# A change to a kernel

A Trainium2 kernel in raw Bass. Each change is traced through the code before it is run; then its result is given, and at the end why.

## The inputs

From the reference program:

~~~python
kernel_name = 'mk_gnn_resnorm_d4_gnn_r8_260f5a'
~~~

The reference program's inputs, by name, type and shape:

~~~text
x: float32 [1250, 512]
src: int32 [21250]
dst: int32 [21250]
edge_attr_4: float32 [21250, 4]
edge_attr_8: float32 [21250, 8]
L0_gnn_W_gat: float32 [512, 512]
L0_gnn_att_src: float32 [8, 64]
L0_gnn_att_dst: float32 [8, 64]
L0_gnn_gat_bias: float32 [512]
L0_gnn_bn_gamma: float32 [512]
L0_gnn_bn_beta: float32 [512]
L0_gnn_W_skip: float32 [512, 512]
L0_gnn_b_skip: float32 [512]
L1_gnn_W_up0: float32 [128, 128]
L1_gnn_W_up1: float32 [128, 128]
L1_gnn_W_mlp1: float32 [8, 64]
L1_gnn_W_mlp2: float32 [64, 64]
L1_gnn_W_mlp3: float32 [64, 64]
L1_gnn_W_mlp4: float32 [64, 512]
L1_gnn_W_out0: float32 [256, 128]
L1_gnn_W_out1: float32 [256, 128]
L2_gnn_W: float32 [512, 512]
L2_gnn_a: float32 [1024, 1]
L2_gnn_base_w: float32 [512, 512]
L2_gnn_spline_w: float32 [512, 512, 8]
L3_gnn_w: float32 [512, 1024]
~~~

## The kernel

This version passes the check below. Parts that the changes do not touch are left out, as marked.

~~~python
import numpy as np
import concourse.bass as bass
from concourse import mybir
from contextlib import ExitStack
N, D, E = 1250, 512, 21250
H, C = 8, 64
MUL, HID = 128, 64
NP, NB = 125, 10
KT = D // 128
EC = E // NP
GT = 4
GS = GT * 128
G = (E + NB * (GS - 1)) // GS
G += G % 2
RW = 16
R_DL, R_SRCF, R_SRCI, R_Y, R_F = 0, 1, 2, 4, 8
NEG = -1.0e30
SLOPE = 0.2
EPS = 1e-5
# ... lines 20 to 25 stand in the diff
SILU2 = 1.679177
WR = 5
DB = 32
NDB = -(-N // DB)
TP = 2 * GT
NT = G * GT
LEAD = 2
HALF = N // 2 + 1
SPAN = 2 * HALF
NBK = 2 * NB
NPAIR = NT // 2
WP = 4
SKIP0 = 3
NQ = 4
NDG = G // 2
DGB = 4
NSM = 17
AHEAD = 3
assert NB % WR == 0 and G % 4 == 0
HB = NB // 2
assert E + NDB * 127 <= NT * 128 and G % 4 == 0
assert NP * NB == N and NP * EC == E and ROUNDS * SB == EC and ROUNDS % 2 == 1
class Chain:
    def __init__(self, eng, sem):
        self.eng, self.sem, self.n, self.i, self.per, self.at = eng, sem, 0, None, 0, 0
    def link(self, ins):
        ins.then_inc(self.sem, 1)
        self.at += 1
        if self.i is None:
            self.n, self.at = self.n + self.at, 0
            self.eng.wait_ge(self.sem, self.n)
        else:
            self.eng.wait_ge(self.sem, self.i * self.per + (self.n + self.at))
    def trail(self, ins):
        ins.then_inc(self.sem, 1)
        self.at += 1
        self.eng.wait_ge(self.sem, (0 if self.i is None else self.i * self.per) + (self.n + self.at - 1))
    def enter(self, i, per):
        self.i, self.per, self.at = i, per, 0
    def leave(self, times):
        assert self.at == self.per, (self.at, self.per)
        self.n += times * self.per
        self.i, self.at = None, 0
def build(nc, a, out):
    f32, i32, u32 = mybir.dt.float32, mybir.dt.int32, mybir.dt.uint32
    f32r = mybir.dt.float32r
    bf16, f16, u16 = mybir.dt.bfloat16, mybir.dt.float16, mybir.dt.uint16
    ALU = mybir.AluOpType
    ACT = mybir.ActivationFunctionType
    X = mybir.AxisListType.X
    ctx = ExitStack()
    with ctx:
        def sb(name, shape, dt=f32):
            return ctx.enter_context(nc.sbuf_tensor(name, shape, dt))
        def dram(name, shape, dt=f32):
            return nc.dram_tensor(name, shape, dt, kind="Internal").ap()
        def sem(name):
            return ctx.enter_context(nc.semaphore(name))
        recs = dram("recs", (128 * NT, RW))
        as_rows = dram("as_rows", (2 * H, N))
        uv_rows = dram("uv_rows", (2 * H, N))
        den_rows = dram("den_rows", (H, N))
        rec_rows = dram("rec_rows", (H, N))
        h3_rows = dram("h3_rows", (G // 2, 128, GS))
        xup = dram("xup", (N, D))
        x_sb = sb("x_sb", [NP, NB, D])
        cnt_d = sb("cnt_d", [NP, NB * SPAN], u16)
# ... lines 93 to 105 left out
        iota_src = sb("iota_src", [128, N], f16)
        iota_dst = sb("iota_dst", [128, NP], f32)
        gblk = sb("gblk", [1, NPAIR // WP], i32)
        w32, gcol_k = sb("w32", [NBK, WP]), sb("gcol_k", [NBK, 1])
        epsc = sb("epsc", [128, 1])
        mv = sb("mv", [NP, NB, 2])
        bst = sb("bst", [NP, NB, 6])
        rstd = sb("rstd", [NP, NB])
        deg = sb("deg", [NP, NB])
        ARENA = 29550
        arena = sb("arena", [128, ARENA])
        def at(off, shape, dt=f32):
            size = int(np.prod(shape[1:]))
            words = size if dt in (f32, f32r, i32, u32) else (size + 1) // 2
            assert off + words <= ARENA
            v = arena[:shape[0], off:off + words]
            if dt != f32:
                v = v.bitcast(dt)
            if len(shape) == 3:
                v = v.rearrange("p (a b) -> p a b", a=shape[1])
            if len(shape) == 4:
                v = v.rearrange("p (a b c) -> p a b c", a=shape[1], b=shape[2])
            return v
        PS = ctx.enter_context(nc.psum_tensor("PS", [128, 8, 512], f32))
        o = [0]
        def nxt(shape, dt=f32):
            v = at(o[0], shape, dt)
            o[0] += int(np.prod(shape[1:]))
            return v
        srci, dsti = nxt([NP, EC], i32), nxt([NP, EC], i32)
        dstf, blk, posf = (nxt([NP, EC]) for _ in range(3))
        pos = nxt([NP, EC], u32)
        o[0] += 2 * NB * EC
        a4, a8, rec = nxt([NP, EC, 4]), nxt([NP, EC, 8]), nxt([NP, EC, RW])
        EMP = NT // 4
        tot, base = nxt([NP, NBK]), nxt([NP, NBK])
        ngi, ngf, gend, gbase = nxt([128, NBK], i32), nxt([128, NBK]), nxt([128, NBK]), nxt([128, NBK])
        ind_k = nxt([NBK, NPAIR])
        empty = nxt([128, EMP, RW])
        assert o[0] <= 12000
        b_rows = at(12000, [128, D])
        xT = at(13000, [128, KT, N])
        w_gat, w_skip = at(18000, [128, KT, D]), at(20048, [128, KT, D])
        att_d = at(22096, [128, KT, 2 * H])
        wgT = at(26000, [128, KT, D])
        h_sb = at(23120, [NP, NB, D])
        wa = sb("wa", [128, KT, 32])
        rows4 = cnt_s[:, 2:4, :].rearrange("p a n -> p (a n)").bitcast(f32)
        blk_i, dl_i = at(12520, [NP, EC], i32), at(12790, [NP, EC], i32)
        blk_e = at(12700, [NP, EC], f16)
        mask_e = cnt_s[:].rearrange("p b n -> p (b n)")[:, 0:NDB * EC].rearrange("p (b e) -> p b e", b=NDB)
        cum_e = cnt_d[:, 0:NDB * EC].bitcast(f16).rearrange("p (b e) -> p b e", b=NDB)
        val_e = at(1020, [NP, NDB, EC], u16)
        mask_k, cum_k, val_k = at(1020, [NP, NBK, EC], u16), at(2720, [NP, NBK, EC], f16), at(4420, [NP, NBK, EC], u16)
        id_k, half_k = blk_e, posf
        sc = sb("sc", [NP, NB, 2 * H])
        rows16 = cnt_s[0:2 * H, 0:2, :].rearrange("p a n -> p (a n)").bitcast(f32)
        mx1 = sb("mx1", [NP, NB])
        mxh = sb("mxh", [NP, H, NB])
        uv = sb("uv", [NP, NB, 2 * H])
        c8 = sb("c8", [NP, 2, NB])
        c2 = sb("c2", [NP, 2, NB])
        sc8 = sb("sc8", [NP, H, NB])
        sc2 = sb("sc2", [NP, H, NB])
        rden = sb("rden", [NP, NB])
        tile_i, lane_i = dsti, blk.bitcast(i32)
# ... lines 172 to 178 stand in the diff
        tile_oh = cnt_s[:].rearrange("p b n -> p (b n)")[:, 4 * N:4 * N + SBUFS * PR * 2 * NT].bitcast(f16)\
            .rearrange("p (a c t) -> p a c t", a=SBUFS * PR, t=2)
        srt_s, srt_d = sb("srt_s", [128, NT]), sb("srt_d", [128, NT], f16)
        oh_src = at(1020, [128, 2 * WP, 640], bf16)
        oh_dst = at(11000, [128, 2 * WP, 2 * NP], bf16).rearrange("p a (c t) -> p a c t", t=2)
        cnt_f = at(1020, [NP, 2, N])
        rec_sb = at(9300, [128, NDG, 2 * GT * RW])
        cnt_ev = at(28300, [NP, 3, HALF], u16)
        nomask = at(13000, [NP, NB, N], bf16)
        as_b = at(2000, [NP, 2, N])
        junk = at(4600, [NP, 2, N], bf16)
        uvrow_sb = at(28300, [2 * H, N])
        UV = at(0, [NP, 2, 2, N])
        wt = at(5000, [NP, WR, N])
        OT = at(13000, [128, KT, N])
        hs = at(19300, [NP, NB, 3 * C])
        rrow = at(21400, [128, N])
        drow = at(28300, [128, N])
        dcol = sb("dcol", [NP, 2, NB])
        rcol = sb("rcol", [NP, 2, NB])
        fT = at(5900, [128, 2, GS])
        hid1, hid2, hid3 = at(19300, [128, 4, GS]), at(21348, [128, 3, GS]), at(7600, [128, 3, GS])
        w_m1, w_m2, w_m3 = sb("w_m1", [128, 128]), sb("w_m2", [128, 128]), sb("w_m3", [128, 128])
        bnp = sb("bnp", [128, 3, KT])
        bst1 = sb("bst1", [128, KT, 5, 6])
        mv1 = sb("mv1", [128, KT, 2])
        scl1 = sb("scl1", [128, KT])
        shf1 = sb("shf1", [128, KT])
        acc = at(0, [128, NDB * 256])
        ring = at(10240, [128, 2 * GT, D])
        xT1 = at(14336, [128, KT, N])
        xup_st = at(19500, [NP, 2, D])
        prod = at(14336, [128, 4, 8 * MUL])
        sel4 = at(18944, [128, 4, 4 * DB])
        eq4 = at(19500, [128, 2, 4 * DB])
        h3 = at(23530, [128, 2, GS])
        w_up0, w_up1 = at(25504, [128, MUL]), at(25632, [128, MUL])
        w_m4 = at(25952, [128, 4 * MUL])
        w_o0, w_o1 = at(26464, [128, 2, MUL]), at(26720, [128, 2, MUL])
        msgT = at(10240, [128, 8, NDB * DB])
        gidx = sb("gidx", [128, 2, TP], u32)
        gslot = sb("gslot", [128, 2, TP * RW])
        P50 = at(0, [NP, NB, N])
        UV2 = at(12500, [NP, 2, N])
        t2, e2 = at(15000, [NP, 2, N]), at(17500, [NP, 2, N])
        wa2 = sb("wa2", [128, KT, 32])
        rows4b = at(0, [128, N])
        w_l2a, w_l2b = at(0, [128, 3, D]), at(7000, [128, D])
        w2T = at(9300, [128, KT, D])
        expw = sb("expw", [1, 1])
        a2r, a2 = sb("a2r", [2 * KT, 128]), sb("a2", [128, 2, KT])
        xT2 = at(20480, [128, KT, N])
        st_b = at(10800, [NP, N])
        nomask2 = at(12100, [NP, NB, N], bf16)
        junk2 = at(18800, [NP, 2, N], bf16)
        aggr = at(16600, [128, KT, N])
        rden2 = at(21700, [128, N])
        Psum = at(25500, [NP, N])
        aggT = at(0, [128, KT, N])
        basis = at(5000, [128, 2, KT * HB * NP])
        w_sp = at(12500, [128, 2, KT * D])
        sv, sa, sbb, sa2, sb2 = (at(o, [128, KT * HB * NP]) for o in (10000, 16600, 19100, 21600, 24100))
        cen = sb("cen", [128, NSPL])
        cslot = sb("cslot", [128, 2])
        w_l3 = at(0, [128, 2 * KT, D])
        cnt50 = at(4100, [NP, NB, N])
# ... lines 245 to 333 left out
        s_scattered0 = sem("s_scattered0")
# ... lines 335 to 340 left out
        s_lane_cp = sem("s_lane_cp")
# ... lines 342 to 443 left out
        def _(sp):
# ... lines 445 to 479 left out
            sp.wait_ge(s_scattered0, 16 * SB * (ROUNDS // 2 + 1))
            sp.wait_ge(s_scattered1, 16 * SB * (ROUNDS // 2))
# ... lines 482 to 542 left out
        def _(pool):
# ... lines 544 to 571 left out
            for c in range(EC):
# ... lines 573 to 587 left out
                pool.dma_start(dcol[:], den_rows[bass.ds(i * 2, 2), :].rearrange("h (p j) -> p h j", p=NP)).then_inc(s_den_io, 16)
                pool.wait_ge(s_rrow_ok, i + 1)
                pool.nop(nofuse=True)
                pool.dma_start(rec_rows[bass.ds(i * 2, 2), :].rearrange("h (p j) -> p h j", p=NP), rcol[:]).then_inc(s_den_io, 16)
                pool.wait_ge(s_den_io, i * 96 + 64)
                pool.wait_ge(s_norm_ok, i + 1)
                pool.nop(nofuse=True)
                for q in range(2):
                    pool.dma_start(rrow[q * C:(q + 1) * C, :], rec_rows[bass.ds(i * 2 + q, 1), :].to_broadcast([C, N]))\
                        .then_inc(s_den_io, 16)
            pool.wait_ge(s_gelu_ok, 1)
            pool.memset(acc, 0.0).then_inc(s_acc_zero, 1)
            for sl in range(2):
                pool.wait_ge(s_xup_out0 if sl == 0 else s_xup_out1, 16 * NB // 2)
            with pool.Fori(0, G // 4) as i:
                for par in range(2):
                    pool.wait_ge(s_gld_in0 if par == 0 else s_gld_in1, i * 16 + 16)
                    pool.nop(nofuse=True)
                    g3 = gld[:, par, :]
                    pool.wait_ge(s_sel_ok, i * (2 * TP) + (TP * par + TP))
                    pool.nop(nofuse=True)
                    pool.tensor_copy(gidx[:, par, :], g3.bitcast(u32).rearrange("p (t k) -> p t k", k=RW)[:, :, R_SRCI])
                    pool.tensor_copy(gslot[:, par, :], g3).then_inc(s_gidx_ok, 1)
                    pool.wait_ge(s_gidx_ok, i * 2 + (par + 1))
                    pool.nop(nofuse=True)
                    for m in range(TP):
                        if m % 2 == 0:
                            pool.wait_ge(s_prod_ok, i * (2 * TP) + (TP * par + m + 2))
                            pool.nop(nofuse=True)
                        pool.indirect_dma_start(out=ring[:, m, :], out_offset=None, in_=xup,
                                                in_offset=bass.IndirectOffsetOnAxis(gidx[:, par, m:m + 1], 0))\
                            .then_inc(s_gath[m], 16)
            pool.wait_ge(s_sp_free, 2 + 2 * (NSPL + 1))
            for k in range(NB):
                pool.tensor_copy(cnt50[:, k, :], cnt_s[:, k, :]).then_inc(s_p3_ok, 1)
        @block.tensor
        def _(pe):
            t = nc.tensor
            def transposes(src, ready, done, copied, banks, copied0=0):
                for b in range(NB):
                    if ready is not None:
                        pe.wait_ge(*ready(b))
                    if b >= 2:
                        pe.wait_ge(copied, copied0 + b - 1)
                    for k in range(KT):
                        ins = t.transpose(PS[:, banks[b % 2], k * 128:k * 128 + NP], src(b, k), ident[:NP, :NP])
                    ins.then_inc(done, 1)
            def node_product(lhs, rhs, nk, done, copied, banks, cols=D):
                for b in range(NB):
                    if b >= 2:
                        pe.wait_ge(copied, b - 1)
                    for k in range(nk):
                        ins = t.matmul(PS[:NP, banks[b % 2], 0:cols], lhs(b, k), rhs(k), start=(k == 0), stop=(k == nk - 1))
                    ins.then_inc(done, 1)
            def blk_of(v):
                return lambda b, k: v[:, k, b * NP:(b + 1) * NP]
            def uv_transposes(src, nr, done, b0):
                for b in range(NB):
                    ins = t.transpose(PS[:nr, b0 + b // 4, (b % 4) * NP:(b % 4 + 1) * NP], src[:, b, 0:nr], ident[:NP, :NP])
                ins.then_inc(done, 1)
            pe.wait_ge(s_consts, 1)
            pe.wait_ge(s_tot_ok, 1)
            t.matmul(PS[:NP, 1, 0:NDB], upper[:NP, :NP], tot_e[:], start=True, stop=True)
            t.matmul(PS[:, 1, 64:64 + NDB], ones[:NP, 0:128], tot_e[:], start=True, stop=True).then_inc(s_order_ps, 1)
            def count_order():
                pe.wait_ge(s_tot_ok, 2)
                t.matmul(PS[:NP, 0, 0:NBK], upper[:NP, :NP], tot, start=True, stop=True)
# ... lines 655 to 661 stand in the diff
                        ins = t.matmul(PS[:, q, 0:NT], lane[:, r, :, e], tile_oh[:, r, :, e],
                                       start=(j == 0 and n == 0), stop=(j == ROUNDS - 1 and n == SB - 1))
                ins.then_inc(s_order_ps, 1)
            def x_block(b):
                if b % HB == 0:
                    pe.wait_ge(s_x_in if b == 0 else s_x_in1, 16)
                if b >= 2:
                    pe.wait_ge(s_xt_cp, b - 1)
                for k in range(KT):
                    ins = t.transpose(PS[:, 4 + b % 2, k * 128:k * 128 + NP], x_sb[:, b, k * 128:(k + 1) * 128], ident[:NP, :NP])
                ins.then_inc(s_xt_ps, 1)
            def node_block(b, w, done, copied):
                if b >= 2:
                    pe.wait_ge(copied, b - 1)
                for k in range(KT):
                    ins = t.matmul(PS[:NP, 6 + b % 2, :], xT[:, k, b * NP:(b + 1) * NP], w[:, k, :], start=(k == 0), stop=(k == KT - 1))
                ins.then_inc(done, 1)
            def quad_rows(w, xt, q, bank, done):
                n0, n1 = q * 512, min(N, (q + 1) * 512)
                for k in range(KT):
                    ins = t.matmul(PS[32 * k:32 * k + 32, bank, 0:n1 - n0], w[:, k, :], xt[:, k, n0:n1], start=True, stop=True,
                                   tile_position=(0, 32 * k))
                ins.then_inc(done, 1)
            def row_part(q):
                if q == 2:
                    pe.wait_ge(s_r4_cp, 2)
                pe.wait_ge(s_r4_cp, q + 1)
                n0, n1 = q * 512, min(N, (q + 1) * 512)
                t.matmul(PS[:2 * H, 2 + q % 2, 0:n1 - n0], sel_r[:NP], rows4[:, n0:n1], start=True, stop=True).then_inc(s_rows_ps, 1)
            def w_transposed(c):
                if c >= 2:
                    pe.wait_ge(s_wa_cp, c - 1)
                for k in range(KT):
                    ins = t.transpose(PS[:, 2 + c % 2, k * 128:(k + 1) * 128], w_gat[:, k, c * 128:(c + 1) * 128], ident[:])
                ins.then_inc(s_wt_ps, 1)
            def gat_block(b):
                pe.wait_ge(s_xt_cp, b + 1)
                node_block(b, w_gat, s_h_ps, s_h_cp)
            for b in range(NB):
                x_block(b)
            pe.wait_ge(s_w0_in, 16 * (1 + 2 * H))
            for b in range(HB):
                gat_block(b)
            for c in range(KT):
                w_transposed(c)
            pe.wait_ge(s_wa_cp, KT)
            for m in range(KT):
                for c in range(KT):
                    ins = t.matmul(PS[:, 2, m * 2 * H:(m + 1) * 2 * H], wgT[:, c, m * 128:(m + 1) * 128], att_d[:, c, :],
                                   start=(c == 0), stop=(c == KT - 1))
            ins.then_inc(s_wt_ps, 1)
            gat_block(HB)
            count_order()
            for b in range(HB + 1, NB - 2):
                gat_block(b)
            pe.wait_ge(s_order_cp, 2)
            t.matmul(PS[:NDB, 3, 0:1], gbase_e[0:1, :], ones[0:1, 0:1], start=True, stop=True)
            t.matmul(PS[:NBK, 3, 8:9], gbase[0:1, :], ones[0:1, 0:1], start=True, stop=True).then_inc(s_gc_ps, 1)
            for j in range(ROUNDS):
                sort_batch(j)
                if j in (3, 8):
                    gat_block(NB - 2 + j // 8)
                if j == ROUNDS - 4:
                    pe.wait_ge(s_wa_cp, KT + 1)
                    pe.wait_ge(s_gc_cp, 1)
                    quad_rows(wa, xT, 0, 2, s_r4_ps)
                    quad_rows(wa, xT, 1, 3, s_r4_ps)
                if j == ROUNDS - 3:
                    pe.wait_ge(s_r4_cp, 1)
                    quad_rows(wa, xT, 2, 2, s_r4_ps)
                if j == ROUNDS - 2:
# ... lines 733 to 1065 left out
                for k in range(NB):
                    if b == 0:
                        pe.wait_ge(s_p3_ok, k + 1)
                    ins = t.matmul(PS[:NP, b % 2, :], cnt50[:, k, b * NP:(b + 1) * NP], z_sb[:, k, :],
                                   start=(k == 0), stop=(k == NB - 1))
                ins.then_inc(s_y3_ps, 1)
        @block.scalar
        def _(act):
            A = nc.scalar.activation
            act.dma_start(x_sb[:, 0:HB, :], a["x"].rearrange("(b p) n -> p b n", p=NP)[:, 0:HB, :]).then_inc(s_x_in, 16)
            act.dma_start(w_gat, kview(a["L0_gnn_W_gat"])).then_inc(s_w0_in, 16)
            def ln_sqrt(layer, b):
                act.wait_ge(s_ln_var, (layer - 1) * NB + b + 1)
                A(rstd[:, b:b + 1], mv[:, b, 1:2], ACT.Sqrt, bias=epsc[:NP, :]).then_inc(s_ln_sd, 1)
            def evac_T(dst, done, copied, banks, layer=0, then=None):
                if layer:
                    ln_sqrt(layer, 0)
                for b in range(NB):
                    if layer and b + 1 < NB:
                        ln_sqrt(layer, b + 1)
                    act.wait_ge(done, b + 1)
                    A(dst[:, :, b * NP:(b + 1) * NP],
                      PS[:, banks[b % 2], :].rearrange("p (k n) -> p k n", k=KT)[:, :, 0:NP], ACT.Copy).then_inc(copied, 1)
                    if then and b >= 1:
                        then(b - 1)
                if then:
                    then(NB - 1)
            def evac_uv(dst, nr, b0, ok, done):
                act.wait_ge(done, 1)
                for q in range(3):
                    n0, n1 = q * 4 * NP, min(N, (q + 1) * 4 * NP)
                    ins = A(dst[:, n0:n1], PS[:nr, b0 + q, 0:n1 - n0], ACT.Copy)
                ins.then_inc(ok, 1)
            def scale_lanes(j):
                act.wait_ge(s_lane_ok, j + 1)
                if j >= SBUFS:
                    act.wait_ge(s_order_ps, 3 + j - SBUFS)
                for n in range(SB):
                    r, e, c = (j % SBUFS) * PR + n // 2, n % 2, j * SB + n
                    ins = A(lane_dl[:, r, :, e], lane_oh[:, r, :, e], ACT.Copy, scale=dl1[:, c:c + 1])
                ins.then_inc(s_lane_cp, 1)
            def gat_out(b):
                act.wait_ge(s_h_ps, b + 1)
                A(h_sb[:, b, :], PS[:NP, 6 + b % 2, :], ACT.Copy).then_inc(s_h_cp, 1)
            def w_transposed(c):
                act.wait_ge(s_wt_ps, c + 1)
                A(wgT[:, c, :], PS[:, 2 + c % 2, :], ACT.Copy).then_inc(s_wa_cp, 1)
            for b in range(NB):
                act.wait_ge(s_xt_ps, b + 1)
                A(xT[:, :, b * NP:(b + 1) * NP],
                  PS[:, 4 + b % 2, :].rearrange("p (k n) -> p k n", k=KT)[:, :, 0:NP], ACT.Copy).then_inc(s_xt_cp, 1)
            for b in range(HB):
                gat_out(b)
            for c in range(KT):
                w_transposed(c)
            act.wait_ge(s_wt_ps, KT + 1)
            act.wait_ge(s_const0, 1)
            A(wa[:, :, 0:2 * H], PS[:, 2, 0:KT * 2 * H].rearrange("p (k n) -> p k n", k=KT), ACT.Copy).then_inc(s_wa_cp, 1)
            for b in range(HB, NB - 2):
                gat_out(b)
            def quad_out(q, bank):
                n0, n1 = q * 512, min(N, (q + 1) * 512)
                act.wait_ge(s_r4_ps, q + 1)
                A(rows4[:, n0:n1], PS[:NP, bank, 0:n1 - n0], ACT.Copy).then_inc(s_r4_cp, 1)
            def rows_out(q):
                n0, n1 = q * 512, min(N, (q + 1) * 512)
# ... lines 1132 to 1138 stand in the diff
                    quad_out(0, 2)
                    quad_out(1, 3)
                if j == ROUNDS - 2:
                    quad_out(2, 2)
                if j == ROUNDS - 1:
                    rows_out(0)
                    rows_out(1)
            rows_out(2)
            act.wait_ge(s_order_cp, 4)
            def counts_out(n):
                act.wait_ge(s_cnt_ps, n + 1)
                if n >= 3:
                    act.wait_ge(s_cnt_flushed, n - 2)
                psv = PS[:NP, 2 * (n % 3):2 * (n % 3) + 2, :].rearrange("p a n -> p (a n)")[:, 0:HALF]
                A(cnt_ev[:, n % 3, :], psv, ACT.Copy).then_inc(s_cnt_left, 1)
            def skip_out(b):
                act.wait_ge(s_skip_ps, b + 1)
                A(x_sb[:, b, :], PS[:NP, 6 + b % 2, :], ACT.Copy).then_inc(s_skip_cp, 1)
            for n in range(NPAIR):
                counts_out(n)
                if n == 1:
                    act.wait_ge(s_cols_ps, 1)
                    A(sc[:].rearrange("p b n -> p (b n)"), PS[:NP, 6, 0:NB * 2 * H], ACT.Copy).then_inc(s_cols_cp, 1)
                b, part = (n - SKIP0) // (2 * (KT + 1)), (n - SKIP0) % (2 * (KT + 1))
                if part == 2 * KT + 1 and 0 <= b < NB:
                    skip_out(b)
            act.wait_ge(s_rows_out, 16)
            for b in range(NB):
                act.wait_ge(s_cntt_ps, b + 1)
                for q in range(3):
                    j0, j1 = 4 * q, min(NB, 4 * q + 4)
                    ins = A(cnt_s[:, j0:j1, b * NP:(b + 1) * NP],
                            PS[:NP, 3 * (b % 2) + q, 0:(j1 - j0) * NP].rearrange("p (j n) -> p j n", n=NP), ACT.Copy)
                ins.then_inc(s_cnts_cp, 1)
            act.wait_ge(s_scattered0, 16 * SB * (ROUNDS // 2 + 1))
            act.wait_ge(s_scattered1, 16 * SB * (ROUNDS // 2))
            recs_by_lane = recs.rearrange("(p d t) k -> p d (t k)", p=128, t=2 * GT)
            act.dma_start(rec_sb[:, 0:2 * DGB, :], recs_by_lane[:, 0:2 * DGB, :]).then_inc(s_recs_clear, 16)
            act.dma_start(rec_sb[:, 2 * DGB:, :], recs_by_lane[:, 2 * DGB:, :]).then_inc(s_rec_ld1, 16)
            sc0 = 8.0 ** -0.5
            sc1 = SILU2 * float(HID) ** -0.5
            def feat_in(blk):
                act.wait_ge(s_ft_ps, blk + 1)
                if blk >= 2:
                    act.wait_ge(s_mlp_ps, mm_no[1, (blk - 2) * 4 + 3])
                w = width(blk) * 128
                A(fT[:, blk % 2, 0:w], PS[:, 6, 0:w], ACT.Copy).then_inc(s_ft_cp, 1)
            def silu1(n):
                w = width(n // 4) * 128
                act.wait_ge(s_mlp_ps, max(mm_no[1, n], mm_no[2, n - 4] if n >= 4 else 0))
                A(hid1[:, n % 4, 0:w], PS[:, n % 4, 0:w], ACT.Silu, scale=sc0).then_inc(s_hid_ok, 1)
            def silu2(n):
                w = width(n // 4) * 128
                act.wait_ge(s_mlp_ps, max(mm_no[2, n], mm_no[3, n - 3] if n >= 3 else 0))
                A(hid2[:, n % 3, 0:w], PS[:, mlp_bank(2, n), 0:w], ACT.Silu, scale=sc1).then_inc(s_hid_ok, 1)
            def silu3(n):
                w = width(n // 4) * 128
                act.wait_ge(s_mlp_ps, mm_no[3, n])
                if n >= 3:
                    act.wait_ge(s_h3_out[n % 3], 16 * (n // 3))
                A(hid3[:, n % 3, 0:w], PS[:, mlp_bank(3, n), 0:w], ACT.Silu, scale=sc1).then_inc(s_hid_ok, 1)
            def hidden_out(n):
                act.wait_ge(s_hid_ok, silu_no[3, n])
                d0, nd = n // 4 * DGB, width(n // 4)
                act.dma_start(h3_rows[d0:d0 + nd, :, n % 4 * 128:(n % 4 + 1) * 128].rearrange("d p n -> p d n"),
                              hid3[:, n % 3, 0:nd * 128].rearrange("p (d n) -> p d n", d=nd)).then_inc(s_h3_out[n % 3], 16)
# ... lines 1205 to 1369 left out
        def _(dve):
# ... lines 1371 to 1386 left out
            v.tensor_copy(tot_e[:, 0:1], cum_e[:, 0, EC - 1:EC])
            v.tensor_tensor(tot_e[:, 1:NDB], cum_e[:, 1:NDB, EC - 1], cum_e[:, 0:NDB - 1, EC - 1], ALU.subtract).then_inc(s_tot_ok, 1)
            dve.wait_ge(s_rec_in, 48)
            v.tensor_copy(rec[:, :, R_DL], dl_i)
            v.tensor_copy(rec[:, :, R_SRCF], srci)
            v.tensor_copy(rec[:, :, R_SRCI].bitcast(i32), srci)
            v.memset(rec[:, :, 3], 0.0)
            v.tensor_copy(rec[:, :, R_Y:R_Y + 4], a4)
            link(v.tensor_copy(rec[:, :, R_F:R_F + 8], a8))
            dve.wait_ge(s_order_ps, 1)
            link(v.tensor_scalar(ngi_e[:], PS[:, 1, 64:64 + NDB], 127.0, None, ALU.add))
            link(v.tensor_scalar(ngi_e[:], ngi_e[:], 7, None, ALU.arith_shift_right))
            link(v.tensor_copy(ngf_e[:], ngi_e[:]))
            dve.wait_ge(s_consts, 1)
            link(v.tensor_tensor_scan(gend_e[:], ones[:, :NDB], ngf_e[:], 0.0, ALU.mult, ALU.add))
            link(v.tensor_tensor(gbase_e[:], gend_e[:], ngf_e[:], ALU.subtract))
            link(v.tensor_scalar(ngf_e[:], gbase_e[:], 128.0, -1.0, ALU.mult, ALU.add))
            link(v.tensor_tensor(ngf_e[:NP, 1:NDB], ngf_e[:NP, 1:NDB], cum_e[:, 0:NDB - 1, EC - 1], ALU.subtract))
            v.tensor_tensor(base_e[:], PS[:NP, 1, 0:NDB], ngf_e[:NP], ALU.add).then_inc(s_order_cp, 1)
            dve.wait_ge(s_order_cp, 1)
            for b in range(NDB):
                ins = v.scalar_tensor_tensor(val_e[:, b, :], cum_e[:, b, :], base_e[:, b:b + 1], mask_e[:, b, :], ALU.add, ALU.mult)
            link(ins)
            m = NDB
            while m > 1:
                hf = m // 2
                link(v.tensor_tensor(val_e[:, 0:hf, :], val_e[:, 0:hf, :], val_e[:, m - hf:m, :], ALU.add))
                m -= hf
            link(v.tensor_copy(pos.bitcast(i32), val_e[:, 0, :]))
            v.tensor_scalar(blk_i, pos.bitcast(i32), 127, None, ALU.bitwise_and)
            link(v.tensor_scalar(dl_i, pos.bitcast(i32), 7, None, ALU.arith_shift_right))
            link(v.tensor_scalar(blk_i, blk_i, float(NT), None, ALU.mult))
            v.tensor_tensor(pos.bitcast(i32), dl_i, blk_i, ALU.add).then_inc(s_rec_ok, 1)
            v.tensor_copy(dstf, dsti)
            v.tensor_scalar(half_k, rec[:, :, R_SRCF], float(HALF), None, ALU.is_ge)
            dve.wait_ge(s_rec_ok, 1)
            link(v.tensor_scalar(blk_i, dsti, 8388, 4194, ALU.mult, ALU.add))
            link(v.tensor_scalar(dl_i, blk_i, 20, None, ALU.arith_shift_right))
            link(v.tensor_copy(blk, dl_i))
            v.scalar_tensor_tensor(dl1, blk, float(-NP), dstf, ALU.mult, ALU.add)
            link(v.scalar_tensor_tensor(id_k, blk, 2.0, half_k, ALU.mult, ALU.add))
            v.tensor_scalar(dl1, dl1, 1.0, None, ALU.add)
            v.scalar_tensor_tensor(src_f, half_k, float(-HALF), rec[:, :, R_SRCF], ALU.mult, ALU.add)
            for b in range(NBK):
                ins = v.tensor_scalar(mask_k[:, b, :], id_k, float(b), None, ALU.is_equal)
            link(ins)
            link(v.tensor_tensor_scan(cum_k.rearrange("p b e -> p (b e)"), mask_k.rearrange("p b e -> p (b e)"),
                                      mask_k.rearrange("p b e -> p (b e)"), 0.0, ALU.add, ALU.max))
            v.tensor_copy(tot[:, 0:1], cum_k[:, 0, EC - 1:EC])
            v.tensor_tensor(tot[:, 1:NBK], cum_k[:, 1:NBK, EC - 1], cum_k[:, 0:NBK - 1, EC - 1], ALU.subtract).then_inc(s_tot_ok, 1)
            dve.wait_ge(s_order_ps, 2)
            link(v.tensor_scalar(ngi, PS[:, 0, 32:32 + NBK], 255.0, None, ALU.add))
            link(v.tensor_scalar(ngi, ngi, 8, None, ALU.arith_shift_right))
            link(v.tensor_copy(ngf, ngi))
            link(v.tensor_tensor_scan(gend, ones[:, :NBK], ngf, 0.0, ALU.mult, ALU.add))
            link(v.tensor_tensor(gbase, gend, ngf, ALU.subtract))
            link(v.tensor_scalar(ngf, gbase, 256.0, -1.0, ALU.mult, ALU.add))
            link(v.tensor_tensor(ngf[:NP, 1:NBK], ngf[:NP, 1:NBK], cum_k[:, 0:NBK - 1, EC - 1], ALU.subtract))
            v.tensor_tensor(base, PS[:NP, 0, 0:NBK], ngf[:NP], ALU.add).then_inc(s_order_cp, 1)
            dve.wait_ge(s_order_cp, 2)
            for b in range(NBK):
                ins = v.scalar_tensor_tensor(val_k[:, b, :], cum_k[:, b, :], base[:, b:b + 1], mask_k[:, b, :], ALU.add, ALU.mult)
            link(ins)
            m = NBK
            while m > 1:
                hf = m // 2
                link(v.tensor_tensor(val_k[:, 0:hf, :], val_k[:, 0:hf, :], val_k[:, m - hf:m, :], ALU.add))
                m -= hf
            link(v.tensor_copy(blk_i, val_k[:, 0, :]))
# ... lines 1456 to 1461 stand in the diff
            for j in range(ROUNDS):
                if j >= SBUFS:
                    dve.wait_ge(s_order_ps, 3 + j - SBUFS)
                rs = slice((j % SBUFS) * PR, (j % SBUFS + 1) * PR)
                def of_pairs(vals, width):
                    return vals[:, j * SB:(j + 1) * SB].rearrange("p (a t) -> p a t", t=2).unsqueeze(2)\
                        .to_broadcast([NP, PR, width, 2])
                def numbers(width):
                    return iota2[:NP, 0:2 * width].rearrange("p (c t) -> p c t", t=2).unsqueeze(1).to_broadcast([NP, PR, width, 2])
# ... lines 1471 to 1476 stand in the diff
                    if j == 8:
                        ins.then_inc(s_const0, 1)
                if j == 10:
                    dve.wait_ge(s_small_in, 16 * NSM)
                    for k in range(KT):
                        d = w_skip[:, k, k * 128:(k + 1) * 128]
                        v.tensor_tensor(d, d, ident[:], ALU.add)
                    dve.wait_ge(s_gc_ps, 1)
                    v.tensor_copy(gcol_k[:], PS[:NBK, 3, 8:9])
                    v.tensor_copy(gcol[:], PS[:NDB, 3, 0:1]).then_inc(s_gc_cp, 1)
            dve.wait_ge(s_gc_cp, 1)
            v.tensor_scalar(ind_k, iota_src[:NBK, 0:NPAIR], gcol_k[:, 0:1], None, ALU.is_ge)
            v.tensor_scalar(ind[:].rearrange("p i m -> p (i m)"), iota_src[:NDB, 0:NT], gcol[:, 0:1], None, ALU.is_ge).then_inc(s_ind_ok, 1)
            dve.wait_ge(s_const0, 2)
            dve.wait_ge(s_gc_ps, 2)
            v.tensor_scalar(gpk[:].rearrange("p w i -> p (w i)"), PS[0:1, 7, 0:G], -float(1 + 64 + 64 ** 2 + 64 ** 3), None, ALU.add)\
                .then_inc(s_gc_cp, 1)
            v.tensor_scalar(gblk[:], PS[0:1, 7, G:G + NPAIR // WP], -float(1 + 32 + 32 ** 2 + 32 ** 3), None, ALU.add).then_inc(s_gc_cp, 1)
            dve.wait_ge(s_order_ps, ROUNDS + 2)
            v.tensor_copy(srt_s[:], PS[:, 0, 0:NT]).then_inc(s_order_cp, 1)
            v.tensor_scalar(srt_d[:], PS[:, 1, 0:NT], -1.0, None, ALU.add).then_inc(s_order_cp, 1)
            dve.wait_ge(s_gc_cp, 3)
            dve.wait_ge(s_order_cp, 4)
            def dst_onehots(w):
                if w >= 2:
                    dve.wait_ge(s_cnt_ps, WP * (w - 1))
                v.tensor_tensor(oh_dst[:, w % 2 * WP:(w % 2 + 1) * WP],
                                iota2[:, 0:2 * NP].rearrange("p (c t) -> p c t", t=2).unsqueeze(1).to_broadcast([128, WP, NP, 2]),
                                srt_d[:, 2 * WP * w:2 * WP * (w + 1)].rearrange("p (a t) -> p a t", t=2).unsqueeze(2)
                                .to_broadcast([128, WP, NP, 2]), ALU.is_equal).then_inc(s_oha_ok, 1)
            def src_onehots(n):
                if n >= WP:
                    dve.wait_ge(s_cnt_ps, n - WP + 1)
                for e in range(2):
                    ins = v.tensor_scalar(oh_src[:, 2 * (n % WP) + e, 0:HALF], iota_src[:, 0:HALF],
                                          srt_s[:, 2 * n + e:2 * n + e + 1], None, ALU.is_equal)
                ins.then_inc(s_oh_ok, 1)
            def flush_counts(n, word):
                dve.wait_ge(s_cnt_left, n + 1)
                if n >= 1:
                    dve.wait_ge(s_cnt_flushed, n)
                k = ((word >> (5 * (n % WP))) & 31).with_bounds(min_val=0, max_val=NBK - 1)
                dstv = cnt_d[:, bass.ds(k * HALF, HALF)]
                v.tensor_tensor(dstv, cnt_ev[:, n % 3, :], dstv, ALU.add).then_inc(s_cnt_flushed, 1)
            for n in range(NPAIR + 2):
                if n % WP == 0 and n < NPAIR:
                    dst_onehots(n // WP)
                if n < NPAIR:
                    src_onehots(n)
                if n >= 2:
                    if (n - 2) % WP == 0:
                        word = dve.value_load(gblk[0:1, (n - 2) // WP:(n - 2) // WP + 1], min_val=0, max_val=32 ** 4 - 1)
                    flush_counts(n - 2, word)
            dve.wait_ge(s_cnt_flushed, NPAIR)
            cd = cnt_d[:].rearrange("p (b n) -> p b n", n=SPAN)[:, :, 0:N]
            for b in range(NB):
                if b >= 2:
                    dve.wait_ge(s_cntt_ps, b - 1)
                v.tensor_copy(cnt_f[:, b % 2, :], cd[:, b, :]).then_inc(s_cntf_ok, 1)
            def make_mask(mk, cm, loops):
                link(v.tensor_scalar(mk, cm, 0.0, NEG, ALU.is_equal, ALU.mult))
                if loops:
                    for b in range(NB):
                        d = mk[:, b, b * NP:(b + 1) * NP]
                        ins = v.scalar_tensor_tensor(d, ident[:NP, :NP], 0.0, d, ALU.is_equal, ALU.mult)
                    link(ins)
# ... lines 1543 to 1567 left out
            def softmax_terms(nh, center, neigh, mxv, guard):
# ... lines 1569 to 1571 left out
                link(v.scalar_tensor_tensor(mt, mt, SLOPE, mt, ALU.mult, ALU.max))
                link(v.tensor_tensor(uv[:, :, 0:nh], center, mt3, ALU.subtract))
                link(v.scalar_tensor_tensor(uv[:, :, nh:2 * nh], center, SLOPE, mt3, ALU.mult, ALU.subtract))
                v.tensor_scalar(sc8[:, 0:nh, :], neigh, 1.0 - SLOPE, None, ALU.mult)
                link(v.tensor_scalar(sc2[:, 0:nh, :], neigh, SLOPE, None, ALU.mult))
# ... lines 1577 to 1588 left out
            def p_tile(dst, e, cm, ok):
                v.scalar_tensor_tensor(dst, e, 1.0, cm, ALU.min, ALU.mult).then_inc(ok, 1)
# ... lines 1591 to 1604 left out
            def normalise(i):
                o_i = OT[:, bass.ds(i, 1), :].rearrange("p a n -> p (a n)")
                v.tensor_tensor(o_i, o_i, rrow, ALU.mult).then_inc(s_norm_ok, 1)
# ... lines 1608 to 1652 left out
            link(v.tensor_tensor(scl1[:], scl1[:], bnp[:, 1, :], ALU.mult))
            link(v.tensor_tensor(shf1[:], mv1[:, :, 0], bnp[:, 0, :], ALU.add))
            link(v.tensor_tensor(shf1[:], bnp[:, 0, :], shf1[:], ALU.subtract))
            link(v.tensor_tensor(shf1[:], shf1[:], scl1[:], ALU.mult))
# ... lines 1657 to 1660 left out
            def layernorm(layer, add, had=0):
                n0 = (layer - 1) * NB
                for b in range(NB + 1):
# ... lines 1664 to 1666 left out
                    if b >= 1:
                        dve.wait_ge(s_ln_sd, n0 + b)
                        link(v.reciprocal(rstd[:, b - 1:b], rstd[:, b - 1:b]))
                        v.tensor_scalar(x_sb[:, b - 1, :], x_sb[:, b - 1, :], mv[:, b - 1, 0:1], rstd[:, b - 1:b],
                                        ALU.subtract, ALU.mult).then_inc(s_x_ok, 1)
# ... lines 1672 to 1683 left out
            def products(m, par, n, n_pair, n_gath):
# ... lines 1685 to 1698 left out
                v.tensor_tensor(pr[:, :, 0, :], w[:, 0:3:2, :], xg[:, 0:1, :].to_broadcast([128, 2, MUL]), ALU.mult)
                v.tensor_tensor(pr[:, :, 1:4, :], w[:, 1:4:2, :].unsqueeze(2).to_broadcast([128, 2, 3, MUL]),
                                xg[:, 1:4, :].unsqueeze(1).to_broadcast([128, 2, 3, MUL]), ALU.mult).then_inc(s_prod_ok, 1)
# ... lines 1702 to 1728 left out
            def add2(b):
                dve.wait_ge(s_y1_ps, b + 1)
                v.scalar_tensor_tensor(x_sb[:, b, 0:MUL], PS[:NP, 4 + b % 2, 0:MUL], oscale, x_sb[:, b, 0:MUL], ALU.mult, ALU.add)
                xv = x_sb[:, b, MUL:D].rearrange("p (u m) -> p m u", m=3)
                v.scalar_tensor_tensor(xv, PS[:NP, 4 + b % 2, MUL:D].rearrange("p (m u) -> p m u", m=3), oscale, xv,
                                       ALU.mult, ALU.add).then_inc(s_y1_cp, 1)
                dve.wait_ge(s_y1_cp, b + 1)
            layernorm(2, add2)
            link(v.tensor_scalar(nomask2, cnt_s[:], 0.0, NEG, ALU.is_equal, ALU.mult))
# ... lines 1738 to 1742 left out
            link(v.scalar_tensor_tensor(mx1[:], mx1[:], 0.5 * NEG, mx1[:], ALU.is_gt, ALU.mult))
# ... lines 1744 to 1765 left out
            link(v.tensor_scalar(cen[:], cen[:], -KAPPA, KAPPA * (1.0 + 1.0 / STEP), ALU.mult, ALU.add))
# ... lines 1767 to 1773 left out
            for half in range(2):
                cols = slice(half * HB * NP, (half + 1) * HB * NP)
                v.tensor_tensor(aggT[:, :, cols], aggr[:, :, cols],
                                rden2[:, cols].unsqueeze(1).to_broadcast([128, KT, HB * NP]), ALU.mult).then_inc(s_aggT_ok, 1)
            dve.wait_ge(s_aggT_ok, 2)
            for half in range(2):
                with dve.Fori(0, NSPL // 2) as i:
                    ch.enter(i, 4)
                    for par in range(2):
# ... lines 1783 to 1788 left out
                        link(v.tensor_tensor(sa2, sa2, sa, ALU.mult))
                        dve.wait_ge(s_sq2_ok, i * 4 + (16 * half + 2 * par + 2))
                        link(v.tensor_tensor(sb2, sb2, sbb, ALU.mult))
                        dve.wait_ge(s_sp_free, i * 2 + (9 * half + par + 2))
                        v.scalar_tensor_tensor(basis[:, slot, :], sb2, 4.0, sa2, ALU.mult, ALU.subtract).then_inc(s_basis_ok, 1)
# ... lines 1794 to 1807 left out
            def add4(b):
                dve.wait_ge(s_y3_ps, b + 1)
                v.tensor_scalar(fin[:, b % 2, :], PS[:NP, b % 2, :], deg[:, b:b + 1], None, ALU.mult).then_inc(s_fin_ok, 1)
# ... lines 1811 to 1842 left out
~~~

## The check

Each version is built for the chip and then run in the instruction-level simulator with its race detector on. The run must end, and the outputs must be finite and agree with the reference within bounds. A version can fail by a data race, a semaphore race, a deadlock, NaN or inf, wrong values, a read of memory that it has not written, or a refusal by the build. The simulator fills memory that was never written with NaN and refuses most reads of bytes that still belong to an earlier tile. The race detector takes semaphore waits and drains, with what follows from them, as order. Queue order serves between TensorE's matmuls and transposes, except in the row-tile case below; on another engine it does not order a compute instruction's write after an earlier compute instruction's read, whatever the distance. It also counts as data races, when nothing orders them, two engines on one PSUM bank and 32-partition quadrant, reads included; two matmuls from different row tiles of one tiling mode into one bank and quadrant; and two Pool instructions in which different Q7 cores both read or both write the same 16 partitions, the cores being counted from each operand's start partition. A wait on an engine's compute instruction covers its earlier compute instructions. Most reads of SBUF or PSUM bytes last written under another tensor's name are refused, padding included.

## Change 1, to the kernel above

~~~diff
--- before.py
+++ after.py
@@ -20,6 +20,7 @@
 SB = 10
 ROUNDS = EC // SB
 SBUFS = 3
+TAIL = 4
 NSPL = 8
 STEP = 2.0 / 5
 KAPPA = (1.0 / 6.0) ** (1.0 / 3.0)
@@ -172,7 +173,7 @@
         tile_f, lane_f = dstf.bitcast(f16)[:, 0:EC], posf.bitcast(f16)[:, 0:EC]
         src_f = dstf.bitcast(f16)[:, EC:2 * EC]
         PR = SB // 2
-        dl1 = at(6200, [NP, EC])
+        dl1, dl1_h = at(6200, [NP, EC]), at(6374, [NP, EC], f16)
         iota2 = sb("iota2", [128, 2 * NT], f16)
         lane_oh, lane_src, lane_dl = (at(off, [NP, SBUFS * PR, 2 * 128], f16).rearrange("p a (c t) -> p a c t", t=2)
                                       for off in (9980, 1020, 2940))
@@ -655,7 +656,7 @@
                 t.matmul(PS[:, 0, 32:32 + NBK], ones[:NP, 0:128], tot, start=True, stop=True).then_inc(s_order_ps, 1)
             def sort_batch(j):
                 pe.wait_ge(s_sort_ok, j + 1)
-                pe.wait_ge(s_lane_cp, j + 1)
+                pe.wait_ge(s_lane_cp, min(j + 1, ROUNDS - TAIL))
                 for n in range(SB):
                     r, e = (j % SBUFS) * PR + n // 2, n % 2
                     for q, lane in enumerate((lane_src, lane_dl)):
@@ -1132,7 +1133,8 @@
                 act.wait_ge(s_rows_ps, q + 1)
                 A(rows16[:, n0:n1], PS[:2 * H, 2 + q % 2, 0:n1 - n0], ACT.Copy).then_inc(s_rows_cp, 1)
             for j in range(ROUNDS):
-                scale_lanes(j)
+                if j < ROUNDS - TAIL:
+                    scale_lanes(j)
                 if j in (4, 9):
                     gat_out(NB - 2 + j // 9)
                 if j == ROUNDS - 3:
@@ -1456,6 +1458,7 @@
             link(v.tensor_scalar(tile_i, blk_i, 7, None, ALU.arith_shift_right))
             link(v.tensor_scalar(lane_i, blk_i, 127, None, ALU.bitwise_and))
             v.tensor_copy(tile_f, tile_i)
+            v.tensor_copy(dl1_h, dl1)
             link(v.tensor_copy(lane_f, lane_i))
             v.tensor_reduce(sel_r[:], ident[:].rearrange("p (k r) -> p r k", k=KT)[:, 0:2 * H, :], X, ALU.add)
             dve.wait_ge(s_recs_clear, 16 * NQ)
@@ -1471,6 +1474,8 @@
                 v.tensor_tensor(lane_oh[:, rs], numbers(128), of_pairs(lane_f, 128), ALU.is_equal).then_inc(s_lane_ok, 1)
                 v.tensor_tensor(tile_oh[:, rs], numbers(NT), of_pairs(tile_f, NT), ALU.is_equal)
                 dve.wait_ge(s_lane_ok, j + 1)
+                if j >= ROUNDS - TAIL:
+                    v.tensor_tensor(lane_dl[:, rs], lane_oh[:, rs], of_pairs(dl1_h, 128), ALU.mult)
                 v.tensor_tensor(lane_src[:, rs], lane_oh[:, rs], of_pairs(src_f, 128), ALU.mult).then_inc(s_sort_ok, 1)
                 if 4 <= j < 9:
                     ins = v.memset(cnt_d[:, (j - 4) * 2 * SPAN:(j - 3) * 2 * SPAN], 0)
~~~

### Trace

1. The diff, in order.
   - It adds `TAIL = 4`.
   - It adds `dl1_h`, 170 f16 values at arena word 6374.
   - PE's `s_lane_cp` wait is capped at `ROUNDS - TAIL`.
   - ACT skips `scale_lanes(j)` for the last four rounds.
   - DVE copies `dl1` to `dl1_h` before the loop.
   - DVE writes `lane_dl[:, rs]` from `lane_oh` and `dl1_h` in those rounds.

   With EC = 21250/125 = 170, ROUNDS = 17, so rounds 13 to 16 move to DVE.

2. Does `dl1_h` land on live bytes? Its 85 words occupy 6374 to 6458. `dl1` occupies 6200 to 6369. Summing the `nxt` calls gives `a4` at 4420, `a8` at 5100 to 6459 and `rec` from 6460. The new tile therefore sits in the tail of `a8`. The last printed read of `a8` is `link(v.tensor_copy(rec[:, :, R_F:R_F + 8], a8))`, which DVE waits out. The DMAs filling it precede `dve.wait_ge(s_rec_in, 48)`. `val_k` is 1700 words from 4420 and ends at 6119. `lane_dl` spans 2940 to 4859 and `lane_oh` 9980 to 11899, so both miss it.

3. Is `dl1` final at `v.tensor_copy(dl1_h, dl1)`? The `+ 1.0` write is unlinked, but `link(ins)` after the `mask_k` loop waits on a later DVE instruction and covers it. The next line after the new copy, `link(v.tensor_copy(lane_f, lane_i))`, makes DVE wait on an instruction after the copy. `dl1_h` is complete before round 13.

4. Shapes and values of the new multiply. `of_pairs(dl1_h, 128)` slices ten columns, giving [125, 5, 128, 2], equal to `lane_oh[:, rs]` and `lane_dl[:, rs]`. All are f16 in SBUF starting at partition 0, so the different-quadrant hang in the Trainium skill's VectorE page is not met. `dl1` holds local numbers 1 to 125, exact in f16, multiplied by 0 or 1. The matmul sees the values ACT would have written.

5. Read after write on `lane_oh`: at j = 13 DVE signals `s_lane_ok` to 14, then executes `dve.wait_ge(s_lane_ok, j + 1)` with 14. The new line follows that wait. At j = 16 the value is 17, with the same order.

6. Can the write to `lane_dl` meet an earlier reader or writer? Round 13 uses slot 1, last used by round 10. DVE waits for `s_order_ps >= 3 + 13 - 3 = 13`. The two count steps give 2 and batch j brings it to 3 + j, so 13 means batch 10 is complete. Batch 10 itself waited for `s_lane_cp` 11, so ACT's write of `lane_dl` and read of `lane_oh` in round 10 are also behind it. Rounds 14 and 15 follow batches 11 and 12, with lane waits 12 and 13. Round 16 reuses slot 1 after batch 13.

7. Round 16 needs one more look: DVE itself read `lane_oh` slot 1 in round 13, and queue order alone does not protect the rewrite. Batch 13 waited for `s_sort_ok` 14, signalled by the later `lane_src` multiply, which covers the new multiply. DVE's wait for `s_order_ps` 16 carries that back.

8. Does PE see the DVE-made `lane_dl`? For j = 13 its lane wait is `min(14, 13) = 13`. Its `s_sort_ok` wait is 14, raised by the instruction directly after the new one, and a wait covers earlier instructions of that engine. At j = 12 the lane wait is 13, met by ACT's thirteenth increment; at j = 0 it is 1. No unreachable value remains.

9. Waits removed from ACT: `s_lane_ok` 14 to 17 and `s_order_ps` 13 to 16. What leaned on them? `quad_out(0, 2)` at j = 14 writes `rows4` after `s_r4_ps` 1, which PE raises after `sort_batch(13)`. That batch already waited for `s_sort_ok` 14. `rows_out` waits for `s_rows_ps`, and later counting waits for `act.wait_ge(s_order_cp, 4)`. `gat_out` runs at j = 4 and 9, outside the removed range.

10. Could a cycle form? DVE's tail rounds need PE batches 10 to 13, batches 10 to 12 need ACT rounds up to 12, and those precede the quad waits in ACT's queue. Removing ACT from rounds 13 to 16 only drops edges. No printed wait asks `s_lane_cp` for more than 13; unprinted ones are not judged.

11. Forecast: no fault found. The riskiest access is DVE's `lane_dl` write over a slot formerly owned by ACT and PE; `dve.wait_ge(s_order_ps, 3 + j - SBUFS)` closes it, with `s_sort_ok` publishing the result. The version should pass.

Verdict before the run: it passes the check (chance of passing: 93 in 100).

### Result

The version passed the check. It also gave the right result on a Trainium2 chip.

## Why change 1 passed

A near version failed with a data race:

~~~text
RaceCondition: Single-core race (core 0)
WRITE(arena) without proper synchronization with prior op READ(arena) that updates s_scattered0 to 16, but this WRITE only waited on s_scattered0 >= 0. The prior op is SDMA packets on SWDGE queue 0 (qPoolDynamic) engines 0,1,2,3,4 (#0 on engine 0).
Prior Instruction I-371 :  PL DMACopy out=[dt.float32@recs_set:[[16, 26624], [1, 16]]] in=[dt.float32@arena_set+6460:[[29550, 125], [1, 16]], dt.uint32@arena_set+850:[[29550, 125], [1, 1]], R[Pool_last_index_369]] queue=qPoolDynamic mode=Copy oob_is_err=True cce_op=AluOpType.bypass single_packet=False ant_dge_precooked=False  update:S[s_scattered0]+=16
[cut]
~~~

From that version to this one:

~~~diff
--- before.py
+++ after.py
@@ -174,5 +174,5 @@
         src_f = dstf.bitcast(f16)[:, EC:2 * EC]
         PR = SB // 2
-        dl1, dl1_h = at(6200, [NP, EC]), at(6376, [NP, EC], f16)
+        dl1, dl1_h = at(6200, [NP, EC]), at(6374, [NP, EC], f16)
         iota2 = sb("iota2", [128, 2 * NT], f16)
         lane_oh, lane_src, lane_dl = (at(off, [NP, SBUFS * PR, 2 * 128], f16).rearrange("p a (c t) -> p a c t", t=2)
~~~

`dl1_h` must fit between `dl1` and the `rec` records, which Pool's scatter DMAs read. By the `nxt` calls, `a8` covers words 5100 to 6459 and `rec` starts at 6460, as the message's `arena_set+6460` confirms. `dl1` ends at 6369. The 170 f16 values of `dl1_h` take 85 words, so `at(6374, [NP, EC], f16)` covers 6374 to 6458, inside `a8`, whose printed last read is the linked copy into `rec`.

At 6376 the same tile covers 6376 to 6460. Word 6460 is `R_DL` of each partition's first record. I-371 reads 16 words from there and raises `s_scattered0` to 16. The write had waited only for `s_scattered0 >= 0`, so nothing ordered it after that read. The part of the message shown does not name the writer, but the differing line moves only `dl1_h`, whose one write in the diff is `v.tensor_copy(dl1_h, dl1)`; no printed DVE line before it waits on `s_scattered0`. The deciding rule comes from the code and the message: a compute instruction's write after a DMA's read needs a semaphore wait or a drain from which that DMA's completion follows, or bytes the DMA does not read.

The `lane_dl` handover also holds: `dve.wait_ge(s_order_ps, 3 + j - SBUFS)` covers the old readers, and `s_sort_ok` publishes the new write.

The trace in hindsight. The forecast was right. Step 2 decided it: its bounds, the end of `dl1_h` at 6458 and the start of `rec` at 6460, recount correctly and leave one free word. It did not say how narrow that gap is, and step 11 named the `lane_dl` write as the riskiest access instead, where the near version broke on placement. Steps 6 to 8 do close the slot reuse: `s_order_ps` 13 is batch 10. Step 2's claim that the DMAs filling `a8` precede the `s_rec_in` wait rested on left-out lines, as did step 10's doubt about other `s_lane_cp` waits; the simulator pass settles both for the check, and the chip run gave the right result.

To carry over. When a new tile is placed by hand in an arena, compute its last word in the arena's unit and compare it with the next live buffer, especially one that DMAs still read asynchronously.
